# A change to a kernel

A Trainium2 kernel in raw Bass. Each change is traced through the code before it is run; then its result is given, and at the end why.

## The inputs

The reference program's inputs, by name, type and shape:

~~~text
L0_attn_u: float32 [4, 1024, 256]
L0_attn_Wq: float32 [256, 256]
L0_attn_bq: float32 [256]
L0_attn_Wk: float32 [256, 256]
L0_attn_bk: float32 [256]
L0_attn_Wv: float32 [256, 256]
L0_attn_bv: float32 [256]
L0_attn_ssm_k_kernel: float32 [256, 512]
L0_attn_ssm_k_D: float32 [256]
L0_attn_ssm_kernel: float32 [32, 512]
L0_attn_D: float32 [32]
L0_attn_Wo: float32 [256, 256]
L0_attn_bo: float32 [256]
L0_ffn_Wr: float32 [256, 8]
L0_ffn_W1: float32 [8, 256, 1024]
L0_ffn_W2: float32 [8, 1024, 256]
L0_c: float32 [4, 256]
L0_wmod: float32 [256, 1536]
~~~

## The kernel

This version passes the check below. Parts that the changes do not touch are left out, as marked.

~~~python
from contextlib import ExitStack, contextmanager
import numpy as np
import concourse.bass as bass
from concourse import mybir
ALU = mybir.AluOpType
ACT = mybir.ActivationFunctionType
AX = mybir.AxisListType
F32 = mybir.dt.float32
I32 = mybir.dt.int32
U32 = mybir.dt.uint32
F32R = mybir.dt.float32r
P = 128
B, L, D = 4, 1024, 256
TB = L // P
TILES = B * TB
DC = D // P
# ... lines 17 to 31 left out
E, F, TOPK = 8, 1024, 2
TOKENS = B * L
CAP = -(-TOKENS * TOPK * 5 // (4 * E))
SLOTS = E * CAP
FC = F // P
BLOCKS = CAP // P
NB = (4, 3, 3)
GROUPS = len(NB)
FIRST_BLOCK = tuple(sum(NB[:g]) for g in range(GROUPS))
RING = 4
FILL_FIRST, FILL_HEADS = 4, 24
PAIRS = (E - 2) // 2
WIDE = 3 * D + E
ROW = 2 * D + E
OUT_ROWS = TOKENS + CAP
LISTS = E * BLOCKS
REST = LISTS - BLOCKS
HALF_ROWS = TOKENS // 2
MAGIC = 12582912.0
FIRST, PAIR, LAST = range(GROUPS), range(GROUPS, 3 * GROUPS), range(GROUPS, 2 * GROUPS)
PIECE = 512
PIECES = 2 * DC * F // PIECE
PIECES_OF = tuple(tuple(range(PIECES * g // GROUPS, PIECES * (g + 1) // GROUPS)) for g in range(GROUPS))
# ... lines 55 to 62 stand in the diff
EPS = 1e-5
BANK = 512
ARENA = 27648
def constants():
    block, parity, sample = np.meshgrid(np.arange(CT // 2), np.arange(2), np.arange(P), indexing="ij")
    t = (block * 2 * P + sample * 2 + parity).reshape(HALF, 1)
    m = np.arange(HALF // 2)[None, :]
    angle = 2 * np.pi * ((2 * m + 1) * t % (4 * HALF)) / (4 * HALF)
    forward = np.concatenate([np.cos(angle), -np.sin(angle)], axis=1).astype(np.float32)
    p = np.arange(P)
    same = (p[:, None] // 16) == (p[None, :] // 16)
    token = (np.arange(B)[None, None, :] * L + np.arange(TB)[None, :, None] * P + p[:, None, None]).reshape(P, TILES)
    code = np.where(token < HALF_ROWS, token - HALF_ROWS, token - HALF_ROWS + 1)
    trash = TOKENS + (np.arange(LISTS)[None, :] % BLOCKS) * P + p[:, None] - HALF_ROWS
    table = np.concatenate([np.tile(np.arange(1, P + 1), (P, 1)), np.tile(np.arange(LISTS), (P, 1)), code, trash], axis=1)
    return {
        "dft": forward,
        "idft": np.ascontiguousarray(forward.T),
        "ident": np.eye(P, dtype=np.float32),
# ... lines 82 to 88 stand in the diff
    }
class Chain:
    def __init__(self, eng, sem):
        self.eng, self.sem, self.base, self.n = eng, sem, 0, 0
    def link(self, instruction):
        self.n += 1
        instruction.then_inc(self.sem, 1)
        self.eng.wait_ge(self.sem, self.base + self.n)
    @contextmanager
    def loop(self, times, per):
        start = self.base + self.n
        with self.eng.Fori(0, times) as i:
            self.base, self.n = i * per + start, 0
            yield i
            assert self.n == per, (self.n, per)
        self.base, self.n = start + times * per, 0
def adaln_block(nc, u, w_qkv, b_all, k_taps, kD, ssm, sD, w_out, Wr, W1, W2, cT, wmod, K, out):
    with ExitStack() as ctx:
        def sb(name, shape, dt=F32):
            return ctx.enter_context(nc.sbuf_tensor(name, shape, dt))
        def sem(name):
            return ctx.enter_context(nc.semaphore(name))
        qkv = sb("qkv", [P, TILES, WIDE])
        qkv_at = nc.sbuf_base - 4 * TILES * WIDE
        arena = sb("arena", [P, ARENA])
        arena_at = nc.sbuf_base - 4 * ARENA
        qkv_r = nc.alloc_sbuf_tensor_at("qkv_rounded", [P, TILES, WIDE], F32R, offset=qkv_at)
        arena_r = nc.alloc_sbuf_tensor_at("arena_rounded", [P, ARENA], F32R, offset=arena_at)
        ps = ctx.enter_context(nc.psum_tensor("ps", [P, 8, BANK], F32))
        def parts(name, start, shape):
            size = int(np.prod(shape[1:]))
# ... lines 120 to 123 left out
        def region(start, size):
            return arena[:, start:start + size]
        R1, R2, FT, IT, KK0, WO0, WQ0, MA0, BI0, T0 = (
# ... lines 127 to 129 left out
        kk_parity = region(T0 + 1024, 2048)
        wmod_a = region(T0 + 1024, DC * 2 * D).rearrange("p (c n) -> p c n", c=DC)
        wmod_b = region(IT, DC * 4 * D).rearrange("p (c n) -> p c n", c=DC)
        ssm_pad = region(T0 + 3072, PAD)
        mod_row = region(MA0 + PAD, 4 * D)
        kD_row = region(MA0 + PAD + 4 * D, D)
        clamp_a, clamp_b = (region(KK0 + 3328 + D * i, D) for i in range(2))
        x_buf = [region(R1 + 2048 * i, 2048).rearrange("p (t d) -> p t d", t=TB) for i in range(2)]
        h_full = [region(T0 + BANK * i, BANK) for i in range(2)]
        hT_parts = [parts_at(f"hT{i}", (R2 + 2048 * i, (FT, IT)[i] + 2048), [P, DC, L]) for i in range(2)]
        wqkv_parts = [parts_at("wqkv0", (KK0, KK0 + 1536), [P, 3 * D]),
                      parts_at("wqkv1", (KK0 + 768, MA0), [P, 3 * D])]
        wqkvT = region(WQ0, 1536).rearrange("p (c n) -> p c n", c=DC)
        woT = region(WO0, 512).rearrange("p (c n) -> p c n", c=DC)
        bias = region(BI0, 1024)
        dft = region(FT, 2048).rearrange("p (c m) -> p c m", c=CT)
        idft = region(IT, 2048).rearrange("p (j t) -> p j t", j=JP)
        kk_real, kk_imag = (region(start, 1024).rearrange("p (j e) -> p j e", j=JR) for start in (KK0 + 2304, T0 + 3072))
        parity_spec = [region(start, 2048).rearrange("p (j h e) -> p j h e", j=JT, h=2) for start in (T0 + 1024, R2, FT + 2048)]
        spec = region(R1, 2048).rearrange("p (j h e) -> p j h e", j=JT, h=2)
        folded = [[region(start + 1024 * parity, 1024).rearrange("p (j h e) -> p j h e", j=JP, h=2) for parity in range(2)]
                  for start in (T0 + 1024, IT + 2048, KK0)]
        folded_1 = [region(start, 1024).rearrange("p (j h e) -> p j h e", j=JP, h=2) for start in (T0, MA0 + PAD)]
# ... lines 153 to 156 left out
        toep_raw = [region(start, TOEP) for start in (KK0 + 3328, MA0 + 2 * TOEP)]
        toep_parts = [parts(f"toep{i}", start, [P, TOEP]) for i, start in enumerate((KK0, MA0))]
        qy = [region(T0 + 512 * g, 512).rearrange("p (t j i) -> p t j i", t=2 * B, i=NJ) for g in range(4)]
# ... lines 160 to 163 left out
        wo_gated = region(KK0, 4 * DC * D).rearrange("p (b c n) -> p b c n", b=B, c=DC)
        bo_gated = region(T0 + 3072, B * D).rearrange("p (b n) -> p b n", b=B)
        group_ones_r = arena_r[:, KK0 + 3968:KK0 + 3968 + P]
        routing = region(MA0, 2048).rearrange("p (a t e) -> p a t e", a=8, t=TILES)
        logits, _, top_v, top_f, first, second, routed, slot_t = (routing[:, a] for a in range(8))
        both = routing[:, 4:6]
        probs = qkv[:, :, 3 * D:WIDE]
        gate_l = region(T0, 256)
        is_gt = region(T0 + 256, 256)
        is_eq = region(T0 + 512, 256)
        scan = region(T0 + 768, 256)
# ... lines 175 to 181 stand in the diff
        row_max, row_sum = (region(T0 + 2560 + TILES * i, TILES) for i in range(2))
        chosen = region(T0 + 2048, 512).rearrange("p (r t e) -> p r t e", r=2, t=TILES)
        slot = region(T0 + 2656, 64).rearrange("p (r t) -> p r t", r=2)
        slot_hi, slot_lo = (region(T0 + 1280 + 64 * i, 64).rearrange("p (r t) -> p r t", r=2) for i in range(2))
        code_rest, after_half, unused = (region(T0 + start, LISTS) for start in (1408, 1536, 1616))
        table = region(T0 + 3584, P + 2 * LISTS + TILES)
        lane, block_id, code, trash = (table[:, lo:hi] for lo, hi in (
            (0, P), (P, P + LISTS), (P + LISTS, P + LISTS + TILES), (P + LISTS + TILES, P + 2 * LISTS + TILES)))
        from_row, to_row = (region(T0 + 3904 + LISTS * i, LISTS).bitcast(U32) for i in range(2))
        lane_first = arena_r[:, IT:IT + 4096].rearrange("p (t n) -> p t n", n=P)
        lane_second = qkv_r[:, 16:32, 0:D].rearrange("p t (o n) -> p t o n", n=P)
        code_0 = arena_r[:, KK0:KK0 + TILES * BLOCKS].rearrange("p (t n) -> p t n", n=BLOCKS)
        code_of = [arena_r[:, start:start + TILES * REST].rearrange("p (t n) -> p t n", n=REST)
                   for start in (KK0 + TILES * BLOCKS, IT)]
        w_raw = [qkv[:, 16 * i:16 * i + 16, 0:D] for i in range(2)]
        w1_parts = [parts(f"w1_{i}", start, [P, DC * F]) for i, start in enumerate((R1, IT))]
        w2_parts = [arena_r[:, FT:FT + 4096].rearrange("p (a f d) -> p a f d", a=2, d=D),
                    qkv_r[:, 0:16, 2 * D:3 * D].rearrange("p (a f) d -> p a f d", a=2)]
        hid_parts = parts("hidden", KK0, [P, FC * BANK])
        xeT_parts = [[arena_r[:, R2 + 1024 * (2 * a + dc) + 256:R2 + 1024 * (2 * a + dc) + 768] for dc in range(DC)]
# ... lines 202 to 205 left out
        ident = sb("ident_sb", [P, P])
        group_ones = sb("group_ones_sb", [P, P])
        group_before = sb("group_before_sb", [P, P])
        sign = sb("sign_sb", [P, 2])
        eps = sb("eps", [P, 1])
        unread = sb("unread", [P, 1])
        c_sb = sb("c_sb", [P, DC, B])
        c_exp = sb("c_exp", [P, DC, B])
        siluT = sb("siluT", [P, DC, B])
        modT = sb("modT", [P, 4, DC, B])
        stats = sb("stats", [P, TB, 6])
        mean_var = sb("mean_var", [P, TB, 2])
        std = sb("std", [P, TB])
# ... lines 219 to 231 stand in the diff
        mod_dram = nc.dram_tensor("mod_scratch", [B, 4 * D], F32)
        ssm_dram = nc.dram_tensor("ssm_scratch", [HEADS, PAD], F32)
        row_dram = nc.dram_tensor("row_scratch", [TOKENS, ROW], F32)
        chain_v, chain_g = sem("vector_chain"), sem("gpsimd_chain")
        idle_set, x_half_in, var_half, std_half, shift_half, h_half, wmod_late_in = (
            sem(n) for n in ("idle_set", "x_half_in", "var_half", "std_half", "shift_half", "h_half", "wmod_late_in"))
        consts_in, c_in, w_qkv_in, kk_in, kD_in, ssm_in, wmod_in, bias_in, dft_in, idft_in = (
            sem(n) for n in ("consts_in", "c_in", "w_qkv_in", "kk_in", "kD_in", "ssm_in", "wmod_in",
                             "bias_in", "dft_in", "idft_in"))
        eps_set, exp_c, siluT_ready, modT_psum, modT_ready, mod_psum, mod_read, mod_ready, mod_out = (
            sem(n) for n in ("eps_set", "exp_c", "siluT_ready", "modT_psum", "modT_ready", "mod_psum", "mod_read",
                             "mod_ready", "mod_out"))
        ident_in, wo_in = sem("ident_in"), sem("wo_in")
        kkT_ready, kk_spec_psum, ssm_ready, ssm_out = (
            sem(n) for n in ("kkT_ready",
                             "kk_spec_psum", "ssm_ready", "ssm_out"))
        kk_copied, taps_ready = sem("kk_copied"), sem("taps_ready")
        x_in = [sem(f"x_in{i}") for i in range(2)]
        w_qkv_high, w_qkv_low, h_full_ready, hT_low = (
            sem(n) for n in ("w_qkv_high", "w_qkv_low", "h_full_ready", "hT_low"))
        var_ready, std_ready, x_shift_ready, h_ready, hT_psum, hT_high, qkv_psum, qkv_ready = (
            sem(n) for n in ("var_ready", "std_ready", "x_shift_ready", "h_ready", "hT_psum", "hT_high", "qkv_psum",
                             "qkv_ready"))
        spec_psum, spec_ready, parity_used, conv_psum, conv_ready = (
            sem(n) for n in ("spec_psum", "spec_ready", "parity_used", "conv_psum", "conv_ready"))
        k_turned = [sem(f"k_turned{i}") for i in range(2)]
        fold_ready = [sem(f"fold_ready{parity}") for parity in range(2)]
        toep_in = [sem(f"toep_in{i}") for i in range(2)]
        toep_high, toep_low, kv_ready, kv_high, kv_low, mix_psum, mix_read, mod_d_in = (
            sem(n) for n in ("toep_high", "toep_low", "kv_ready", "kv_high", "kv_low", "mix_psum", "mix_read", "mod_d_in"))
        x_again_in = [sem(f"x_again_in{i}") for i in range(2)]
        wo_ready, head_summed, yT_psum, yT_ready, attn_psum, x2_ready, var2_ready, std2_ready = (
            sem(n) for n in ("wo_ready", "head_summed", "yT_psum", "yT_ready", "attn_psum", "x2_ready",
                             "var2_ready", "std2_ready"))
        bo_ready, x_ready = sem("bo_ready"), sem("x_ready")
        shift_ready, norm2_ready, h2_ready, h2T_psum, h2T_ready, logit_psum, logit_ready = (
# ... lines 268 to 273 stand in the diff
        w_high, w_low, xeT_high, xeT_low, hid_high, hid_low = (
            sem(n) for n in ("w_high", "w_low", "xeT_high", "xeT_low", "hid_high", "hid_low"))
        waited, table_in, gates_out, rows_out, x2_out = (
            sem(n) for n in ("waited", "table_in", "gates_out", "rows_out", "x2_out"))
        mark_psum, mark_copied = sem("mark_psum"), sem("mark_copied")
        lanes_ready, codes_ready, code_psum, rest_copied, from_ready, to_ready = (
            sem(n) for n in ("lanes_ready", "codes_ready", "code_psum", "rest_copied", "from_ready", "to_ready"))
        w_in = [sem(f"w_in{i}") for i in range(2)]
        xe_in = [sem(f"xe_in{g}") for g in range(GROUPS)]
        xeT_psum, hid_psum, ye_psum, ye_part, ye_sum, ye_ready = (
            sem(n) for n in ("xeT_psum", "hid_psum", "ye_psum", "ye_part", "ye_sum", "ye_ready"))
        added = [sem(f"added{i}") for i in range(RING)]
        modT_ps = ps[:, 0, 0:4 * DC * B].rearrange("p (m c b) -> p m c b", m=4, c=DC)
        tile_view = qkv[:, :, :].rearrange("p (t b) n -> p t b n", b=B)
        def rows_of(b, lo, hi):
            return tile_view[:, :, bass.ds(b, 1), lo:hi].rearrange("p t o n -> p t (o n)")
        def mod_of(table, b, m, shape):
            return table[:, bass.ds(b, 1), m, :].to_broadcast(shape)
        ALL = [P, TB, D]
        u_tiles = u.rearrange("b (t p) d -> b p t d", p=P)
        out_tiles = out[0:TOKENS, :].rearrange("(b t p) d -> b p t d", p=P, t=TB)
        row_tiles = row_dram[:, :].rearrange("(b t p) d -> b p t d", p=P, t=TB)
        def backwards(v):
            last = v[:, v.shape[1] - 1:v.shape[1]]
            return bass.AP(last.tensor, last.offset, [last.ap[0], [-1, v.shape[1]]])
# ... lines 299 to 309 left out
        def join_parities(dst, src):
            even, odd = (parity_tiles(src, o) for o in range(2))
            nc.vector.tensor_tensor(dst[:, 0:JR // 2], even, odd, ALU.add)
# ... lines 313 to 319 left out
        def turned_half(link):
            nc.vector.scalar_tensor_tensor(s_re[:, :, 1], s_im[:, :, 0], sign[:, 1:2], s_re[:, :, 1], ALU.mult, ALU.add)
            link(nc.vector.scalar_tensor_tensor(s_im[:, :, 1], s_re[:, :, 0], sign[:, 0:1], s_im[:, :, 1], ALU.mult, ALU.add))
        def taps_of(unit):
            return (part[:, :, columns(unit)].unsqueeze(2).to_broadcast([P, JR, 2, COLS]) for part in (kk_real, kk_imag))
        def real_products(link, unit):
            k_re, k_im = taps_of(unit)
            nc.vector.tensor_tensor(t0, k_re, s_re, ALU.mult)
            link(nc.vector.tensor_tensor(t1, k_im, s_im, ALU.mult))
        def real_difference(link):
            link(nc.vector.tensor_tensor(t0, t0, t1, ALU.subtract))
        def imaginary_products(link, unit):
            k_re, k_im = taps_of(unit)
            nc.vector.tensor_tensor(t1, k_re, s_im, ALU.mult)
            link(nc.vector.tensor_tensor(s_re, k_im, s_re, ALU.mult))
        def imaginary_sum(link):
            link(nc.vector.tensor_tensor(s_im, t1, s_re, ALU.add))
        def folded_product(dve, link, unit):
            if unit >= 3:
                dve.wait_ge(conv_psum, CT * (unit - 2))
            for parity, op in enumerate((ALU.add, ALU.subtract)):
# ... lines 341 to 345 left out
        def w_piece(q, part, piece):
            if piece >= PIECES // 2:
                f = 2 * (piece - PIECES // 2)
# ... lines 349 to 357 left out
        def _(sp):
# ... lines 359 to 366 left out
            sp.dma_start(bias, b_all.to_broadcast([P, 4 * D])).then_inc(bias_in, 16)
# ... lines 368 to 373 left out
            for dst, name in ((sign, "sign"), (group_ones, "group_ones"),
                              (group_before, "group_before"), (digit_int, "digit_int"),
                              (expert_id, "expert_id"),
                              (slot_base, "slot_base")):
# ... lines 378 to 404 left out
            for h in range(HEADS):
# ... lines 406 to 408 left out
                if h == 1:
                    sp.dma_start(woT, w_out.rearrange("(c p) n -> p c n", p=P)).then_inc(wo_in, 16)
                    for b in range(B):
                        sp.dma_start(mod_d[:, b].rearrange("p m d -> p (m d)"),
                                     mod_dram[b:b + 1, :].to_broadcast([P, 4 * D])).then_inc(mod_d_in, 16)
                if h == 3:
                    sp.wait_ge(mod_d_in, 16 * B)
                if 4 <= h < 4 + B:
                    sp.dma_start(row_tiles[h - 4, :, :, 0:D],
                                 mod_d[:, h - 4, 3:4, :].to_broadcast(ALL)).then_inc(gates_out, 16)
# ... lines 419 to 444 left out
            for e in range(2, E):
                sp.wait_ge(w_low, PIECES * (e - 1))
                load_weights(e, e % 2)
        @block.gpsimd
        def _(pool):
            chain = Chain(pool, chain_g)
# ... lines 451 to 455 left out
            nc.gpsimd.tensor_tensor(ssm_pad[0:HEADS, TOEP - 1:TOEP], ssm_pad[0:HEADS, TOEP - 1:TOEP], sD_sb[:],
                                    ALU.add).then_inc(ssm_ready, 2)
# ... lines 458 to 460 left out
            for b in range(B):
                for g in range(4):
# ... lines 463 to 465 left out
                    if b == 0 and g == 1:
                        pool.wait_ge(kk_in, 16)
                        pool.wait_ge(kD_in, 16)
                        nc.gpsimd.tensor_tensor(kkT[0:1, 0, :], kkT[0:1, 0, :], kD_row[0:1, :], ALU.add).then_inc(kkT_ready, 1)
# ... lines 470 to 480 left out
            def weights_low(e, pieces):
                q = e % 2
                for piece in pieces:
                    pool.wait_ge(w_high, PIECES * e + piece + 1)
                    nc.gpsimd.tensor_tensor(w_piece(q, 1, piece), raw_piece(q, piece), w_piece(q, 0, piece).bitcast(F32),
                                            ALU.subtract).then_inc(w_low, 1)
            def gather(e, g):
                for j in range(FIRST_BLOCK[g], FIRST_BLOCK[g] + NB[g]):
                    column = e * BLOCKS + j
                    nc.gpsimd.indirect_dma_start(
                        qkv[:, 16 + j, D:WIDE], None, row_dram[:, :],
                        bass.IndirectOffsetOnAxis(ap=from_row[:, column:column + 1], axis=0)).then_inc(xe_in[g], 16)
            def add_rows(e, g):
                for j in range(FIRST_BLOCK[g], FIRST_BLOCK[g] + NB[g]):
# ... lines 495 to 499 left out
                    nc.gpsimd.indirect_dma_start(
                        out[:, :], bass.IndirectOffsetOnAxis(ap=to_row[:, column:column + 1], axis=0),
                        y_sb[column % RING], None, compute_op=ALU.add).then_inc(added[column % RING], 16)
            def h2_rows(b):
# ... lines 504 to 507 left out
                nc.gpsimd.tensor_tensor(rows, rows, mod_d[:, b, 1:2, :].to_broadcast(ALL), ALU.add).then_inc(h2_ready, 1)
# ... lines 509 to 532 left out
        def _(act):
# ... lines 534 to 536 left out
            nc.scalar.activation(c_exp[:], c_sb[:], ACT.Exp, scale=-1.0).then_inc(exp_c, 1)
            act.wait_ge(eps_set, 1)
            nc.scalar.activation(unread[:], eps[:], ACT.Sqrt)
            def scaled_rows(b, tiles):
                x = x_buf[b % 2]
                for t in tiles:
                    last = nc.scalar.activation(x[:, t, :], x[:, t, :], ACT.Identity,
                                                scale=std[:, t:t + 1], bias=shift[:, t:t + 1])
                return last
            def normalize_x(b):
                act.wait_ge(var_ready, b + 1)
                first = TB // 2 if b == 0 else 0
                nc.scalar.activation(std[:, first:TB], mean_var[:, first:TB, 1], ACT.Sqrt, bias=eps[:]).then_inc(std_ready, 1)
# ... lines 550 to 557 left out
            nc.scalar.activation(std[:, 0:TB // 2], mean_var[:, 0:TB // 2, 1], ACT.Sqrt, bias=eps[:]).then_inc(std_half, 1)
# ... lines 559 to 569 left out
            for half in range(2):
                act.wait_ge(kk_spec_psum, half + 1)
                nc.scalar.activation(kk_parity[:, 1024 * half:1024 * half + 1024],
                                     ps[:, 2 * half:2 * half + 2].rearrange("p a n -> p (a n)"),
                                     ACT.Copy, scale=1.0 / HALF).then_inc(kk_copied, 1)
# ... lines 575 to 613 left out
            def normalize(b):
                act.wait_ge(var2_ready, b + 1)
                nc.scalar.activation(std[:], mean_var[:, :, 1], ACT.Sqrt, bias=eps[:]).then_inc(std2_ready, 1)
                act.wait_ge(shift_ready, b + 1)
                for half in range(2):
                    for t in range(half * TB // 2, (half + 1) * TB // 2):
                        last = nc.scalar.activation(tile_view[:, t, b, 2 * D:3 * D], tile_view[:, t, b, D:2 * D], ACT.Identity,
                                                    scale=std[:, t:t + 1], bias=shift[:, t:t + 1])
                    last.then_inc(norm2_ready, 1)
            def h2_turned(b):
                for g in range(4):
                    half, dc = g // 2, g % 2
                    act.wait_ge(h2T_psum, 4 * b + g + 1)
                    nc.scalar.activation(h2T[b][:, dc, half * BANK:(half + 1) * BANK], ps[:, 2 + g % 2], ACT.Identity,
                                         scale=modT[:, 3, dc, b:b + 1], bias=modT[:, 1, dc, b:b + 1]).then_inc(h2T_ready, 1)
# ... lines 629 to 633 left out
            copy(group_ones_r, group_ones[:]).then_inc(ones_ready, 1)
# ... lines 635 to 638 left out
                h2_turned(b)
                if b + 2 < B:
                    y_turned(b + 2)
                if b + 1 < B:
                    normalize(b + 1)
                if b + 2 < B:
                    exponentials(b)
            def weights_high(e, q, pieces):
                for piece in pieces:
                    copy(w_piece(q, 0, piece), raw_piece(q, piece)).then_inc(w_high, 1)
            for b in (B - 2, B - 1):
# ... lines 650 to 656 stand in the diff
                copy(turned_marks[k][0:width, :], ps[0:width, 4 + k, 0:P]).then_inc(mark_copied, 1)
            def turned(n):
                for dc in range(DC):
                    act.wait_ge(xeT_psum, n + 1)
                    copy(xeT_parts[0][dc], ps[:, 6 + dc]).then_inc(xeT_high, 1)
            def groups(pair, ks):
                for k in ks:
                    e, g, n, kb, local = at(pair, k)
                    width = NB[g] * P
                    for f in range(FC):
                        act.wait_ge(hid_psum, FC * n + f + 1)
# ... lines 668 to 671 left out
                    if ks is not LAST:
# ... lines 673 to 676 left out
                        weights_high(e + 1, kk % 2, pieces)
                    for t in range(NB[g]):
# ... lines 679 to 682 left out
                        nc.scalar.activation(y_sb[i], ps[:, 4 + (local + t) % 2, D:2 * D], ACT.Copy,
                                             scale=prob_rows[:, FIRST_BLOCK[g] + t, bass.ds(e, 1)]).then_inc(ye_part, 1)
# ... lines 685 to 690 left out
        def _(dve):
            chain = Chain(dve, chain_v)
            link = chain.link
            def tt(o, a, b_, op):
                return nc.vector.tensor_tensor(o, a, b_, op)
# ... lines 696 to 702 left out
            def finish_stats(b):
# ... lines 704 to 712 left out
                nc.vector.scalar_tensor_tensor(shift[:, first:TB], mean_var[:, first:TB, 0], -1.0, std[:, first:TB],
                                               ALU.mult, ALU.mult).then_inc(x_shift_ready, 1)
                dve.wait_ge(x_shift_ready, b + 1)
            def first_half_stats():
# ... lines 717 to 726 left out
                nc.vector.scalar_tensor_tensor(shift[:, 0:TB // 2], mean_var[:, 0:TB // 2, 0], -1.0, std[:, 0:TB // 2],
                                               ALU.mult, ALU.mult).then_inc(shift_half, 1)
                dve.wait_ge(shift_half, 1)
            def h_rows(b, pieces=range(4)):
                for g in pieces:
# ... lines 732 to 735 left out
                    nc.vector.tensor_scalar(h_full[g % 2], ps[:, g], modT[:, 2, dc, b:b + 1], modT[:, 0, dc, b:b + 1],
                                            ALU.mult, ALU.add).then_inc(h_full_ready, 1)
            def clamp(m):
                v = mod_row[0:B, m * D:(m + 1) * D]
                link(nc.vector.tensor_scalar(clamp_b[0:B, :], v, -1.0, None, ALU.mult))
                nc.vector.tensor_scalar(clamp_a[0:B, :], v, 0.0, 2.0, ALU.is_ge, ALU.mult)
                link(tt(clamp_b[0:B, :], clamp_b[0:B, :], v, ALU.max))
                nc.vector.tensor_scalar_max(clamp_b[0:B, :], clamp_b[0:B, :], 0.25)
                link(nc.vector.tensor_scalar_add(clamp_a[0:B, :], clamp_a[0:B, :], -1.0))
                link(tt(v, clamp_a[0:B, :], clamp_b[0:B, :], ALU.mult))
# ... lines 746 to 754 left out
            def taps_joined():
# ... lines 756 to 758 left out
                for dst, part in ((kk_real, real), (kk_imag, imag)):
                    last = join_parities(dst.unsqueeze(2), kk_parity_view[:, part])
                link(last)
                dve.sem_inc(taps_ready, 1)
            def qkv_rows(b, t):
                dve.wait_ge(qkv_psum, TB * b + t + 1)
                bank = 4 + 2 * (t % 2)
                tt(qkv[:, t * B + b, 0:3 * D], ps[:, bank:bank + 2].rearrange("p a n -> p (a n)")[:, 0:3 * D], bias[:, 0:3 * D],
                   ALU.add).then_inc(qkv_ready, 1)
# ... lines 768 to 807 left out
            tt(siluT[:], c_sb[:], c_exp[:], ALU.mult).then_inc(siluT_ready, 1)
# ... lines 809 to 819 left out
            tt(wqkv_parts[1][1][:], wqkvT[:, 1], wqkv_parts[1][0][:].bitcast(F32), ALU.subtract).then_inc(w_qkv_low, 1)
# ... lines 821 to 865 left out
            def first_products(h, b):
                k_i = tile_view[:, :, b, h * NJ + 2 * D:(h + 1) * NJ + 2 * D].unsqueeze(2).to_broadcast([P, TB, NJ, NJ])
                v_j = tile_view[:, :, b, h * NJ + D:(h + 1) * NJ + D].unsqueeze(3).to_broadcast([P, TB, NJ, NJ])
                return tt(kv_buf[h][:, b::B], k_i, v_j, ALU.mult)
            def products(h, s):
                for g in range(4):
                    tiles = slice(8 * g, 8 * g + 8)
                    k_i = qkv[:, tiles, bass.ds(h * NJ + 2 * D, NJ)].unsqueeze(2).to_broadcast([P, 8, NJ, NJ])
                    v_j = qkv[:, tiles, bass.ds(h * NJ + D, NJ)].unsqueeze(3).to_broadcast([P, 8, NJ, NJ])
                    tt(kv_buf[s][:, tiles], k_i, v_j, ALU.mult).then_inc(kv_ready, 1)
            def gate_and_sum(h, s):
                for g in range(4):
                    tiles = slice(8 * g, 8 * g + 8)
                    q_i = qkv[:, tiles, bass.ds(h * NJ, NJ)].unsqueeze(2).to_broadcast([P, 8, NJ, NJ])
                    dve.wait_ge(mix_psum, 4 * h + g + 6)
                    tt(qy[g], ps[:, 4 * s + g].rearrange("p (t j i) -> p t j i", t=8, i=NJ), q_i,
                       ALU.mult).then_inc(mix_read, 1)
                    dve.wait_ge(mix_read, 4 * h + g + 1 + 8)
                    dve.sem_inc(waited, 1)
                    nc.vector.tensor_reduce(qkv[:, tiles, bass.ds(h * NJ, NJ)],
                                            qy[g], AX.X, ALU.add).then_inc(head_summed, 1)
# ... lines 887 to 901 left out
            tt(bo_gated, bias[:, 3 * D:4 * D].unsqueeze(1).to_broadcast([P, B, D]), mod_d[:, :, 0, :], ALU.mult).then_inc(bo_ready, 1)
            gate_and_sum(HEADS - 2, 0)
            for b in range(B):
                tt(wo_gated[:, b], woT, mod_d[:, b, 0:1, :].to_broadcast([P, DC, D]), ALU.mult).then_inc(wo_ready, 1)
            gate_and_sum(HEADS - 1, 1)
            def add_bias(b):
                dve.wait_ge(bo_ready, 1)
                dve.wait_ge(x_again_in[b % 2], 16 * (b // 2 + 1))
                tt(x_again[b % 2], x_again[b % 2], bo_gated[:, b:b + 1, :].to_broadcast(ALL), ALU.add).then_inc(x_ready, 1)
            def residual(b):
# ... lines 912 to 914 left out
                tt(rows_of(b, D, 2 * D), att, x_again[b % 2], ALU.add).then_inc(x2_ready, 1)
# ... lines 916 to 927 left out
                nc.vector.scalar_tensor_tensor(shift[:], mean_var[:, :, 0], -1.0, std[:], ALU.mult, ALU.mult).then_inc(shift_ready, 1)
# ... lines 929 to 931 left out
            ROUTES = [P, TB, E]
            def centre_logits(b):
                row, greatest = of_row(logits, b), of_row(row_max, b)
                dve.wait_ge(logit_psum, b + 1)
                nc.vector.tensor_copy(row, ps[:, LOGIT_BANK[b], 0:TB * E].rearrange("p (t e) -> p t e", t=TB)).then_inc(logit_ready, 1)
                dve.wait_ge(logit_ready, b + 1)
                link(nc.vector.tensor_reduce(greatest, row, AX.X, ALU.max))
                tt(row, row, greatest.unsqueeze(2).to_broadcast(ROUTES), ALU.subtract).then_inc(centred, 1)
            def choose_experts(b):
                prob, total, lower = of_row(probs, b), of_row(row_sum, b), of_row(row_max, b)
                dve.wait_ge(exp_done, b + 1)
                link(nc.vector.tensor_reduce(total, prob, AX.X, ALU.add))
                link(nc.vector.reciprocal(total, total))
                link(tt(prob, prob, total.unsqueeze(2).to_broadcast(ROUTES), ALU.mult))
# ... lines 946 to 953 left out
                ids = expert_id[:].unsqueeze(1).to_broadcast(ROUTES)
                for which, op in ((lower, ALU.min), (total, ALU.max)):
                    last = tt(which, index[:, :, 0], index[:, :, 1], op)
                link(last)
                for which, mask in ((lower, first), (total, second)):
                    last = tt(of_row(mask, b), ids, which.unsqueeze(2).to_broadcast(ROUTES), ALU.is_equal)
                link(last)
                gate, mark = of_row(picked, b), of_row(routed, b)
                link(tt(mark, of_row(first, b), of_row(second, b), ALU.add))
                link(tt(gate, prob, mark, ALU.mult))
                link(nc.vector.tensor_scalar_add(mark, mark, -1.0))
                for r in range(2):
                    last = tt(gate_cols[:, r, :, b].rearrange("p e q -> p q e"), gate[:, r::2], mark[:, r::2], ALU.add)
                last.then_inc(gate_ready, 1)
            add_bias(0)
            add_bias(1)
            residual(0)
            residual(1)
            for b in range(B):
                if b == B - 1:
                    choose_experts(b - 1)
                if b + 2 < B:
                    add_bias(b + 2)
                centre_logits(b)
                if b + 2 < B:
                    residual(b + 2)
# ... lines 980 to 1019 stand in the diff
            for par in range(2):
                dst = slot_t.rearrange("p (q r b) e -> p q r b e", r=2, b=B)[:, :, par]
                src = ps[:, 2, par * P:(par + 1) * P].rearrange("p (e b q) -> p q b e", e=E, b=B)
                last = nc.vector.tensor_copy(dst, src)
            link(last)
            link(tt(chosen, slot_t.unsqueeze(1).to_broadcast([P, 2, TILES, E]), both, ALU.mult))
            link(nc.vector.tensor_reduce(slot, chosen, AX.X, ALU.add))
            link(nc.vector.tensor_scalar(slot_hi, slot, 1.0 / P, -(P + 1) / 2 / P, ALU.mult, ALU.add))
            link(nc.vector.tensor_scalar_add(slot_hi, slot_hi, MAGIC))
            link(nc.vector.tensor_scalar_add(slot_hi, slot_hi, -MAGIC))
            link(nc.vector.scalar_tensor_tensor(slot_lo, slot_hi, -float(P), slot, ALU.mult, ALU.add))
            dve.wait_ge(table_in, 16)
            def mark_codes(dst, r, lo, hi):
                shape = [P, TILES, hi - lo]
                link(tt(dst, block_id[:, lo:hi].unsqueeze(1).to_broadcast(shape), slot_hi[:, r].unsqueeze(2).to_broadcast(shape),
                        ALU.is_equal))
                tt(dst, dst.bitcast(F32), code.unsqueeze(2).to_broadcast(shape), ALU.mult).then_inc(codes_ready, 1)
            def mark_lanes(r, c):
                if r:
                    dst, shape = lane_second[:, 4 * c:4 * c + 4], [P, 4, 2, P]
                    lanes = lane.unsqueeze(1).unsqueeze(1).to_broadcast(shape)
                    slots = slot_lo[:, 1, 8 * c:8 * c + 8].rearrange("p (t o) -> p t o", o=2).unsqueeze(3).to_broadcast(shape)
                else:
                    dst, shape = lane_first[:, 8 * c:8 * c + 8], [P, 8, P]
                    lanes = lane.unsqueeze(1).to_broadcast(shape)
                    slots = slot_lo[:, 0, 8 * c:8 * c + 8].unsqueeze(2).to_broadcast(shape)
                tt(dst, lanes, slots, ALU.is_equal).then_inc(lanes_ready, 1)
            def row_numbers(v, lo, hi):
                late, none = after_half[:, lo:hi], unused[:, lo:hi]
                nc.vector.tensor_scalar(late, v, 0.0, -1.0, ALU.is_gt, ALU.mult)
                link(nc.vector.scalar_tensor_tensor(none, v, 0.0, trash[:, lo:hi], ALU.is_equal, ALU.mult))
                nc.vector.scalar_tensor_tensor(from_row[:, lo:hi], v, float(HALF_ROWS), late, ALU.add, ALU.add).then_inc(from_ready, 1)
                link(tt(none, none, late, ALU.add))
                nc.vector.scalar_tensor_tensor(to_row[:, lo:hi], v, float(HALF_ROWS), none, ALU.add, ALU.add).then_inc(to_ready, 1)
# ... lines 1054 to 1063 left out
            def turned(n):
                for dc in range(DC):
                    dve.wait_ge(xeT_high, DC * n + dc + 1)
                    tt(xeT_parts[1][dc], ps[:, 6 + dc], xeT_parts[0][dc].bitcast(F32), ALU.subtract).then_inc(xeT_low, 1)
            def second_choices():
                mark_codes(code_of[1], 1, BLOCKS, LISTS)
            def rest_of_rows():
                dve.wait_ge(code_psum, 3)
                dve.wait_ge(rest_copied, 1)
                link(tt(code_rest[:, 0:REST], code_rest[:, 0:REST], ps[:, 3, 0:REST], ALU.add))
                row_numbers(code_rest[:, 0:REST], BLOCKS, LISTS)
            def groups(pair, ks):
                for k in ks:
# ... lines 1077 to 1087 left out
                    for t in range(NB[g]):
                        i, block = (local + t) % RING, FIRST_BLOCK[g] + t
                        dve.wait_ge(ye_part, kb + t + 1)
                        nc.vector.scalar_tensor_tensor(y_sb[i], ps[:, 4 + (local + t) % 2, 0:D], prob_rows[:, block, bass.ds(e, 1)],
                                                       y_sb[i], ALU.mult, ALU.add).then_inc(ye_sum, 1)
                        dve.wait_ge(ye_sum, kb + t + 1)
                        tt(y_sb[i], y_sb[i], gate_rows[:, block], ALU.mult).then_inc(ye_ready, 1)
# ... lines 1095 to 1102 left out
        def _(pe):
            mm, transpose = nc.tensor.matmul, nc.tensor.transpose
            pe.wait_ge(idle_set, 1)
            for _ in range(5):
                mm(ps[:, 7, :], idle[:, 0:P], idle, start=True, stop=True)
            pe.wait_ge(siluT_ready, 1)
            pe.wait_ge(wmod_in, 16)
            def modulation_columns(i, w, lo):
                for dc in range(DC):
                    for c in range(DC):
                        last = mm(modT_ps[:, i, dc], w[:, c, lo + dc * P:lo + (dc + 1) * P], siluT[:, c, :],
# ... lines 1114 to 1117 left out
            def late_modulation():
# ... lines 1119 to 1122 left out
                for a in range(2):
                    for c in range(DC):
                        last = mm(ps[0:B, 1 + a, :], siluT[:, c, :], wmod_b[:, c, a * BANK:(a + 1) * BANK],
# ... lines 1126 to 1228 left out
            for _ in range(FILL_HEADS):
                mm(ps[:, 0, 0:P], group_ones[:], ident[:], start=True, stop=True)
            with pe.Fori(0, HEADS // 2) as hh:
                for s in range(2):
                    h = hh * 2 + s
                    pe.wait_ge(toep_low, h + 1)
                    for g in range(4):
# ... lines 1236 to 1238 left out
                        for o in range(OFFS):
                            lo = max(2 * g, o)
                            if lo <= 2 * g + 1:
                                steps.append((o, lo))
                        for n, (o, lo) in enumerate(steps):
                            cnt = (2 * g + 2 - lo) * B
                            src = slice((lo - o) * B * 64, (lo - o) * B * 64 + cnt * 64)
                            for i, (a, x) in enumerate(PASSES):
                                last = mm(ps[:, 4 * s + g, (lo - 2 * g) * B * 64:BANK],
# ... lines 1248 to 1262 left out
            def attention_out(b):
# ... lines 1264 to 1269 left out
                for tb in range(TB):
                    for cc in range(DC):
                        last = mm(ps[:, 4 + tb // 2, (tb % 2) * D:(tb % 2 + 1) * D], yT[:, cc, tb * P:(tb + 1) * P],
# ... lines 1273 to 1287 left out
            def router(b):
                for tb in range(TB):
                    if tb % 4 == 0:
                        pe.wait_ge(h2T_ready, 4 * b + tb // 2 + 2)
                    for cc in range(DC):
                        last = mm(ps[:, LOGIT_BANK[b], tb * E:(tb + 1) * E], h2T[b][:, cc, tb * P:(tb + 1) * P], wr_sb[:, cc, :],
# ... lines 1294 to 1296 left out
                y_transposes(b)
                attention_out(b)
            for b in range(B):
                h2_transposes(b)
                if b + 2 < B:
                    y_transposes(b + 2)
                router(b)
                if b + 2 < B:
                    attention_out(b + 2)
            pe.wait_ge(gate_ready, B)
            for par in range(2):
                cols = gate_cols[:, par].rearrange("p e b q -> p (e b q)")
# ... lines 1309 to 1321 stand in the diff
                last = transpose(ps[:, 2, par * P:(par + 1) * P], rank[:, par * P:(par + 1) * P], ident[:])
            last.then_inc(slotT_psum, 1)
            def mark_rows(bank, codes, lanes, width, by_chunk):
                for t in range(TILES):
                    if by_chunk and t % 8 == 0:
                        pe.wait_ge(lanes_ready, t // 8 + 1)
                    end = mm(ps[:, bank, 0:width], lanes(t), codes[:, t], start=t == 0, stop=t == TILES - 1)
                end.then_inc(code_psum, 1)
            def mark_rows_turned(k, bank, codes, width, by_chunk):
                for t in range(TILES):
                    if by_chunk and t % 8 == 0:
                        pe.wait_ge(lanes_ready, t // 8 + 1)
                    end = mm(ps[0:width, bank, 0:P], codes[:, t], lane_first[:, t], start=t == 0, stop=t == TILES - 1)
# ... lines 1335 to 1350 left out
            def groups(pair, ks):
                for k in ks:
                    e, g, n, kb, local = at(pair, k)
                    q, width = k // GROUPS % 2, NB[g] * P
                    if g == 0:
                        pe.wait_ge(w_low, PIECES * (e + 1) - (PIECES // 2 if ks is FIRST else 0))
                    pe.wait_ge(xeT_low, DC * (n + 1))
                    for f in range(FC):
# ... lines 1359 to 1362 left out
                        for dc in range(DC):
                            for i, (a, x) in enumerate(PASSES):
                                last = mm(ps[:, f % 4, 0:width], w1_parts[q][a][:, dc * F + f * P:dc * F + (f + 1) * P],
# ... lines 1366 to 1370 left out
                    if ks is FIRST and g == 0:
                        pe.wait_ge(w_low, PIECES)
                    for t in range(NB[g]):
# ... lines 1374 to 1376 left out
                        for f in range(FC):
# ... lines 1378 to 1380 left out
                            mm(ps[:, bank].rearrange("p (a d) -> p a d", a=2), high, w2_parts[q][:, :, f], start=f == 0, stop=False)
                            last = mm(ps[:, bank, 0:D], low, w2_parts[q][:, 0, f], start=False, stop=f == FC - 1)
# ... lines 1383 to 1392 left out
def kernel(**inputs):
# ... lines 1394 to 1397 left out
    given = {name: np.asarray(a) for name, a in inputs.items()}
    attn = {name[8:]: a for name, a in given.items() if name.startswith("L0_attn_")}
    wo = attn["Wo"].reshape(D, NJ, HEADS).transpose(2, 1, 0).reshape(D, D)
    laid_out = {
        "u": attn["u"],
        "w_qkv": np.concatenate([attn["Wq"].T, attn["Wv"].T, attn["Wk"].T], axis=1),
        "b_all": np.concatenate([attn["bq"], attn["bv"], attn["bk"], attn["bo"]])[None, :],
# ... lines 1405 to 1415 left out
    for name, a in laid_out.items():
        a = np.ascontiguousarray(a)
        arrays[f"in_{name}"] = a
        args.append(nc.dram_tensor(f"in_{name}", a.shape, mybir.dt.from_np(a.dtype), kind="ExternalInput").ap())
# ... lines 1420 to 1425 left out
    return r.results[0]["out"][:TOKENS].reshape(B, L, D)
~~~

## The check

Each version is built for the chip and then run in the instruction-level simulator with its race detector on. The run must end, and the outputs must be finite and agree with the reference within bounds. A version can fail by a data race, a semaphore race, a deadlock, NaN or inf, wrong values, a read of memory that it has not written, or a refusal by the build. The simulator fills memory that was never written with NaN and refuses most reads of bytes that still belong to an earlier tile.

## Change 1, to the kernel above

~~~diff
--- before.py
+++ after.py
@@ -55,8 +55,10 @@
 PIECES_OF_FIRST = ((),) + tuple(tuple(range(PIECES * g // (GROUPS - 1), PIECES * (g + 1) // (GROUPS - 1)))
                                 for g in range(GROUPS - 1))
 PASSES = ((0, 0), (0, 1), (1, 0))
-ROUNDS = 5
-BITS = 30
+RADIX, ROUNDS = 8, 10
+GATES = TOKENS * E // P
+EXACT = 4
+SIGNED = RADIX - 1 - EXACT
 LOGIT_BANK = (2, 2, 0, 1)
 MODS = 6
 SA, CA, GA, SB, CB, GB = range(MODS)
@@ -82,7 +84,7 @@
         "sign": np.stack([1.0 - 2.0 * (p % 2), 2.0 * (p % 2) - 1.0], 1).astype(np.float32),
         "group_ones": same.astype(np.float32),
         "group_before": (same & (p[:, None] < p[None, :])).astype(np.float32),
-        "digit_int": np.tile(np.append(4 ** np.arange(BITS // 2 - 1, -1, -1)[:, None] * np.arange(4), [0] * 4).astype(np.int32), (P, 1)),
+        "digit_int": np.tile(np.append(RADIX ** np.arange(ROUNDS - 1, -1, -1)[:, None] * np.arange(RADIX), [0] * RADIX).astype(np.int32), (P, 1)),
         "expert_id": np.tile(np.arange(E, dtype=np.float32), (P, 1)),
         "slot_base": ((p // 16) * CAP).astype(np.float32)[:, None],
         "table": table.astype(np.float32),
@@ -175,7 +177,7 @@
         rank = region(T0 + 1024, 256)
         keep = region(T0 + 1280, 256)
         ones_l = region(T0 + 1536, 256)
-        junk = [region(T0 + start, 256) for start in (1792, 3072, 3328)]
+        junk = [region(T0 + start, 256) for start in (1024, 1792, 3072, 3328)]
         picked = region(T0 + 2048, 256).rearrange("p (t e) -> p t e", t=TILES)
         top_i = region(T0 + 2304, 256).bitcast(U32).rearrange("p (t e) -> p t e", t=TILES)
         gate_cols = region(T0 + 2816, 256).rearrange("p (r e b q) -> p r e b q", r=2, e=E, b=B)
@@ -219,13 +221,16 @@
         shift = sb("shift", [P, TB])
         wr_sb = sb("wr_sb", [P, DC, E])
         sD_sb = sb("sD_sb", [HEADS, 1])
-        digit_int = sb("digit_int_sb", [P, 4 * (BITS // 2 + 1)], I32)
-        reached = sb("reached", [P, 4, 4])
+        digit_int = sb("digit_int_sb", [P, RADIX * (ROUNDS + 1)], I32)
+        half_ones = arena_r[:, KK0 + 3840:KK0 + 3968]
+        next_cand, reached = (region(KK0 + 2560 + RADIX * RADIX * i, RADIX * RADIX).rearrange("p (d o) -> p d o", o=RADIX)
+                              for i in range(2))
         expert_id = sb("expert_id_sb", [P, E])
         slot_base = sb("slot_base_sb", [P, 1])
-        cand = sb("cand", [P, 4], I32)
-        next_cand = sb("next_cand", [P, 4, 4], I32)
-        count = sb("count", [P, 4], F32R)
+        theta = sb("theta", [P, 1], I32)
+        cand = sb("cand", [P, RADIX], I32)
+        count = sb("count", [P, RADIX], F32R)
+        signs = sb("signs", [P, SIGNED + 1], F32R)
         need = sb("need", [P, 1])
         row_total = sb("row_total", [P, 1])
         before = sb("before", [P, 1])
@@ -268,6 +273,7 @@
             sem(n) for n in ("shift_ready", "norm2_ready", "h2_ready", "h2T_psum", "h2T_ready",
                              "logit_psum", "logit_ready"))
         ones_ready = sem("ones_ready")
+        cand_ready, signs_ready = sem("cand_ready"), sem("signs_ready")
         centred, exp_done, gate_ready, gateT_psum, count_ready, count_psum, slots_ready, slotT_psum = (
             sem(n) for n in ("centred", "exp_done", "gate_ready", "gateT_psum", "count_ready",
                              "count_psum", "slots_ready", "slotT_psum"))
@@ -650,7 +656,18 @@
                 exponentials(b)
             act.wait_ge(w_in[0], 48)
             act.wait_ge(x2_ready, B)
-            weights_high(0, 0, range(PIECES))
+            nc.scalar.activation(half_ones, group_ones[:], ACT.Copy, scale=-0.5)
+            act.wait_ge(gateT_psum, 1)
+            for n in range(ROUNDS):
+                act.wait_ge(cand_ready, n + 1)
+                for i in range(SIGNED):
+                    d = EXACT + 1 + i
+                    with nc.allow_low_precision(reason="whole numbers up to 256"):
+                        last = nc.scalar.activation(ps[:, 5 + i, 0:256], ps[:, 0, 0:256], ACT.Sign, scale=-1.0,
+                                                    bias=cand[:, d:d + 1].bitcast(F32), accum_out=signs[:, i + 1:i + 2])
+                last.then_inc(signs_ready, 1)
+                if n < PIECES:
+                    weights_high(0, 0, (n,))
             act.wait_ge(h2_ready, B)
             for k, width in enumerate((BLOCKS, REST)):
                 act.wait_ge(mark_psum, k + 1)
@@ -980,40 +997,48 @@
                     choose_experts(b)
             choose_experts(B - 1)
             nc.vector.memset(ones_l, 1.0)
-            nc.vector.tensor_scalar(count[:, 0:1], slot_base[:], 0.0, float(CAP), ALU.mult, ALU.add)
-            nc.vector.tensor_copy(cand[:], digit_int[:, 0:4])
+            nc.vector.tensor_scalar(count[:], expert_id[:], 0.0, float(GATES // 2), ALU.mult, ALU.add)
+            nc.vector.tensor_scalar(signs[:], expert_id[:, 0:SIGNED + 1], 0.0, None, ALU.mult)
+            nc.vector.tensor_copy(cand[:], digit_int[:, 0:RADIX]).then_inc(cand_ready, 1)
             dve.wait_ge(gateT_psum, 1)
             link(nc.vector.tensor_copy(gate_l, ps[:, 0, 0:256]))
-            SQUARE = [P, 4, 4]
-            with chain.loop(BITS // 2 // ROUNDS, 3 * ROUNDS) as turn:
-                for i in range(ROUNDS):
-                    n = turn * ROUNDS + i
-                    for d in range(1, 4):
-                        last = nc.vector.tensor_scalar(junk[d - 1], gate_l, cand[:, d:d + 1].bitcast(F32), None, ALU.is_ge, ALU.add,
-                                                       accum_out=count[:, d:d + 1])
-                    last.then_inc(count_ready, 1)
-                    link(tt(next_cand[:], cand[:].unsqueeze(1).to_broadcast(SQUARE),
-                            digit_int[:, bass.ds(n * 4 + 4, 4)].unsqueeze(2).to_broadcast(SQUARE), ALU.bitwise_or))
-                    dve.wait_ge(count_psum, n + 1)
-                    link(nc.vector.scalar_tensor_tensor(reached[:], ps[:, 1, 0:4].unsqueeze(1).to_broadcast(SQUARE), float(CAP),
-                                                        next_cand[:].bitcast(F32), ALU.is_ge, ALU.mult))
-                    link(nc.vector.tensor_reduce(cand[:].bitcast(F32), reached[:], AX.X, ALU.max))
-            th = cand[:, 0:1].bitcast(F32)
+            SQUARE = [P, RADIX, RADIX]
+            dve.wait_ge(cand_ready, 1)
+            for n in range(ROUNDS):
+                for d in range(1, EXACT + 1):
+                    last = nc.vector.tensor_scalar(junk[d - 1], gate_l, cand[:, d:d + 1].bitcast(F32), None, ALU.is_ge, ALU.add,
+                                                   accum_out=count[:, d:d + 1])
+                last.then_inc(count_ready, 1)
+                link(tt(next_cand.bitcast(I32), cand[:].unsqueeze(1).to_broadcast(SQUARE),
+                        digit_int[:, RADIX * (n + 1):RADIX * (n + 2)].unsqueeze(2).to_broadcast(SQUARE), ALU.bitwise_or))
+                dve.wait_ge(count_psum, n + 1)
+                link(nc.vector.scalar_tensor_tensor(reached, ps[:, 1, 0:RADIX].unsqueeze(1).to_broadcast(SQUARE), float(CAP),
+                                                    next_cand, ALU.is_ge, ALU.mult))
+                nc.vector.tensor_reduce(cand[:].bitcast(F32), reached, AX.X, ALU.max).then_inc(cand_ready, 1)
+                dve.wait_ge(cand_ready, n + 2)
+            link(nc.vector.tensor_scalar_add_int(cand[:, 1:2], cand[:, 0:1], 1))
+            nc.vector.tensor_scalar(junk[0], gate_l, cand[:, 1:2].bitcast(F32), None, ALU.is_ge, ALU.add,
+                                    accum_out=count[:, 1:2]).then_inc(count_ready, 1)
+            dve.wait_ge(count_psum, ROUNDS + 1)
+            link(nc.vector.scalar_tensor_tensor(reached[:, 0, 0:1], ps[:, 1, 1:2], float(CAP), cand[:, 1:2].bitcast(F32),
+                                                ALU.is_ge, ALU.mult))
+            link(tt(theta[:].bitcast(F32), reached[:, 0, 0:1], cand[:, 0:1].bitcast(F32), ALU.max))
+            th = theta[:].bitcast(F32)
             nc.vector.tensor_scalar(is_gt, gate_l, th, None, ALU.is_gt, ALU.add,
                                     accum_out=count[:, 1:2]).then_inc(count_ready, 1)
             link(nc.vector.tensor_scalar(is_eq, gate_l, th, None, ALU.is_equal, ALU.add, accum_out=row_total[:]))
-            dve.wait_ge(count_psum, BITS // 2 + 1)
+            dve.wait_ge(count_psum, ROUNDS + 2)
             link(nc.vector.tensor_scalar(need[:], ps[:, 1, 1:2], -1.0, float(CAP), ALU.mult, ALU.add))
             nc.vector.tensor_tensor_scan(scan, ones_l, is_eq, 0.0, ALU.mult, ALU.add).then_inc(count_ready, 1)
-            dve.wait_ge(count_ready, BITS // 2 + 2)
-            dve.wait_ge(count_psum, BITS // 2 + 2)
+            dve.wait_ge(count_ready, ROUNDS + 3)
+            dve.wait_ge(count_psum, ROUNDS + 3)
             link(nc.vector.tensor_copy(before[:], ps[:, 1, 0:1]))
             link(nc.vector.scalar_tensor_tensor(rank, scan, before[:], is_eq, ALU.add, ALU.subtract))
             link(nc.vector.scalar_tensor_tensor(rank, rank, need[:], is_eq, ALU.is_lt, ALU.mult))
             link(tt(keep, is_gt, rank, ALU.add))
             link(nc.vector.tensor_tensor_scan(scan, ones_l, keep, 0.0, ALU.mult, ALU.add))
             nc.vector.tensor_copy(row_total[:], scan[:, 255:256]).then_inc(count_ready, 1)
-            dve.wait_ge(count_psum, BITS // 2 + 3)
+            dve.wait_ge(count_psum, ROUNDS + 4)
             link(nc.vector.tensor_scalar(before[:], ps[:, 1, 0:1], slot_base[:], None, ALU.add))
             nc.vector.scalar_tensor_tensor(rank, scan, before[:], keep, ALU.add, ALU.mult).then_inc(slots_ready, 1)
             dve.wait_ge(slotT_psum, 1)
@@ -1309,13 +1334,16 @@
                 last = transpose(ps[:, 0, par * P:(par + 1) * P], cols, ident[:])
             last.then_inc(gateT_psum, 1)
             pe.wait_ge(ones_ready, 1)
-            for i in range(BITS // 2):
-                pe.wait_ge(count_ready, i + 1)
-                mm(ps[:, 1, 0:4], group_ones_r, count[:], start=True, stop=True).then_inc(count_psum, 1)
-            pe.wait_ge(count_ready, BITS // 2 + 1)
-            mm(ps[:, 1, 0:4], group_ones_r, count[:], start=True, stop=True).then_inc(count_psum, 1)
+            for n in range(ROUNDS):
+                pe.wait_ge(count_ready, n + 1)
+                mm(ps[:, 1, 0:RADIX], group_ones_r, count[:], start=True, stop=False)
+                pe.wait_ge(signs_ready, n + 1)
+                mm(ps[:, 1, EXACT:RADIX], half_ones, signs[:], start=False, stop=True).then_inc(count_psum, 1)
+            for n in range(2):
+                pe.wait_ge(count_ready, ROUNDS + 1 + n)
+                mm(ps[:, 1, 0:4], group_ones_r, count[:, 0:4], start=True, stop=True).then_inc(count_psum, 1)
             for n in (2, 3):
-                pe.wait_ge(count_ready, BITS // 2 + n)
+                pe.wait_ge(count_ready, ROUNDS + 1 + n)
                 mm(ps[:, 1, 0:1], group_before[:], row_total[:], start=True, stop=True).then_inc(count_psum, 1)
             pe.wait_ge(slots_ready, 1)
             for par in range(2):
~~~

### Trace

1. Hunks in diff order.
- Constants: RADIX 8, ROUNDS 10, GATES = 4096·8/128 = 256, EXACT 4, SIGNED 3.
- `digit_int` host table: 10·8+8 = 88 columns.
- `junk`: fourth buffer at T0+1024, which is also `rank`.
- Buffers: `half_ones` at KK0+3840..3968; `next_cand`, `reached` at KK0+2560..2688; new `theta`, `signs`; `cand`, `count` widened to 8.
- Semaphores `cand_ready`, `signs_ready`.
- ACT: writes `half_ones`, then ten rounds reading bank 0 and writing banks 5, 6, 7, with expert 0's weight pieces between rounds.
- DVE: unrolled rounds, an added +1 test, renumbered waits.
- PE: two matmuls a round into bank 1, then two exact counts and two prefix matmuls.

2. Table values. Row n holds 8^(9-n)·d. The largest search value is 2^30−1 = 0x3FFFFFFF, above 1.0 = 0x3F800000. The last read slice is `RADIX * (n + 1):RADIX * (n + 2)` at n=9, columns 80:88, the zeros. In bounds, so the final `next_cand` equals `cand`.

3. Count arithmetic. Initially `count` is 128 in all eight columns. Column 0 sums over 16 rows to 2048, which is at least CAP = 1280, so digit 0 is always accepted. Columns 1..4 are overwritten by exact counts. Columns 5..7 stay 128. ACT writes `signs[:, i + 1:i + 2]` for d=5,6,7, meaning signs columns 1,2,3. The second matmul targets `ps[:, 1, EXACT:RADIX]`, bank columns 4..7: column 4 gets signs column 0, which is zero, and 5..7 get the rest. Sign(cand − gate) sums to less − greater, so 128 − 0.5·sum = greater + equal/2. The mapping is right.

4. Do half-counted ties spoil the threshold? Let T be the largest value with count(≥T) ≥ CAP. A candidate below T has greater ≥ CAP and passes; one above T fails. Only T itself can be wrongly refused, and then the later digits climb to T−1. The added test tries cand+1 with column 1, which is exact. So the method closes, if the +1 is an integer add.

5. Is it? `tensor_scalar_add_int(cand[:, 1:2], cand[:, 0:1], 1)` runs on VectorE, and the Trainium skill (VectorE specifications) says integer operands are converted and exact only below 2^24. Here cand is near 10^9. Suppose the 1 is lost or rounded. A rounded value above T is refused, one at or below cand loses to `ALU.max`, so the final theta is T or T−1. With T−1, `is_gt` keeps everything ≥ T; for a single gate equal to T that is exactly CAP rows, the same selection. Only duplicate gates at T would differ. How the builder lowers this method is not printed. This stays a small residual risk, not a shown fault.

6. Accumulation flags. First matmul `start=True, stop=False` over columns 0:8 sets bits; second `start=False` on 4:8 adds. The next `start=True` comes after `count_ready` n+2, which DVE raises only after its linked read of bank 1. No open group is cleared elsewhere in bank 1. Integers and halves of this size survive F32R.

7. Counts of semaphores. `count_ready`: 10 rounds, then +1 test 11, is_gt 12, scan 13, row_total 14. PE waits 1..10, then ROUNDS+1+n = 11, 12, then 13, 14. `count_psum` reaches 14; DVE waits 11, 12, 13, 14. They agree. `cand_ready`: 1 initially, 11 after the loop; ACT waits 1..10, DVE 1..11. `signs_ready` reaches 10, PE waits 1..10.

8. Overwrites in a round. ACT reads `cand` columns 5..7; DVE's reduce rewrites `cand` after `count_psum` n+1, which follows `signs_ready` n+1, on ACT's last Sign. ACT is a strict FIFO. ACT rewrites `signs` after `cand_ready` n+2, behind the matmul that read it. DVE's own reads after writes pass through `link` or `cand_ready`. Round 0, round 5 and round 9 have the same chain. Initial `signs` columns are written before the `cand` copy that carries the increment.

9. Bank 0. ACT waits `gateT_psum` 1 and `cand_ready` 1; DVE raises `cand_ready` before its own `gateT_psum` wait and then issues `tensor_copy(gate_l, ps[:, 0, 0:256])`. So ACT's first Sign and this copy can both read bank 0, with nothing between them. The Trainium skill (PSUM bank collisions) says two engines reading one bank and quadrant raise an error on silicon. Both are reads, so no bytes depend on the order; whether the simulator's detector reports a read beside a read is not shown. This is the most serious hazard found. Later rounds read SBUF `gate_l` on DVE, so only the first round has this overlap.

10. Banks 5..7. `attention_out` writes banks 4..7, DVE's residual reads them before `x2_ready` B, which ACT awaits. The marks in banks 4, 5 and the xeT banks 6, 7 are printed only after slot numbers exist, behind the last `signs_ready`. ACT writes fp32 there, a legal width.

11. SBUF overlap. `code_0` covers KK0..320 and `code_of[0]` 320..2560, so `next_cand` begins exactly after. `wo_gated` ends at 2048. `half_ones` ends where `group_ones_r` begins, 3968. Both are written before reading. `junk[0]` on `rank` is dead before `rank` is written. Owners in omitted lines cannot be seen.

12. Space. Small tensors before: 256+64+16+64+16 = 416 bytes; after: 352+4+32+32+16 = 436. Growth is 20 bytes before padding. Main blocks are 99328+110592 = 209920 of about 212,800, leaving about 2,900; ident and the two group matrices take 1536 and the printed small ones about 1100. It fits on the printed lines.

13. Deadlock through the moved weights? Pieces 0..7 now follow rounds 0..7; PIECES is 8, so all are made. The rounds need `gate_ready`, `count_ready`, `ones_ready`, none of which needs `w_low`. The printed PE wait on `w_low` is in `groups`, after the rounds. GpSimd waiting on `w_high` merely waits longer.

14. Operand legality. The stt ops take one PSUM input each; bitwise_or has both inputs I32. The Sign accumulator to F32R stands inside `allow_low_precision`. `half_ones` is written as F32R through ACT.

15. Weighing. Values, counts and orders hold. The riskiest new access is ACT's bank 0 read beside DVE's copy, harmless to data and closed against writers by `act.wait_ge(gateT_psum, 1)`; a strict bank detector would make it B. The integer add is next. The forecast is a pass, with moderate confidence.

Verdict before the run: it passes the check (chance of passing: 63 in 100).

### Result

The version failed with a data race.

~~~text
PsumBankConflict: PSUM bank conflict (core 0): Activation READ(ps) and the earlier DVE READ(ps) both use PSUM bank 0, partitions 0-31, and nothing orders them: the earlier instruction is DVE instruction #880 and engine Activation is only synchronized with DVE instructions through #879.
Prior Instruction I-3440 : DVE TensorCopy wait:S[gateT_psum]>=1 out=[dt.float32@arena_set+23552:[[27648, 128], [1, 256]]] in=[dt.float32@ps_set:[[4096, 128], [1, 256]]]  update:S[vector_chain]++1
Current Instruction I-1548 : ACT Activation wait:S[cand_ready]>=1 out=[dt.float32@ps_set+2560:[[4096, 128], [1, 256]], dt.float32r@signs_set+1:[[4, 128], [1, 1]]] in=[dt.float32@ps_set:[[4096, 128], [1, 256]], dt.float32@cand_set+5:[[8, 128], [1, 1]], -1, 0] func=ActivationFunctionType.Sign 
~~~

## Trying a fix

Step 9 found it. In bank 0, DVE #880 (I-3440) is the `gate_l` copy; #879 is the `cand` copy whose `cand_ready` 1 releases Activation's first Sign, I-1548. A repair must raise `cand_ready` only after the bank read; moving the `cand` copy behind `link` does this without another semaphore.

~~~diff
--- before.py
+++ after.py
@@ -1000,7 +1000,7 @@
             nc.vector.tensor_scalar(count[:], expert_id[:], 0.0, float(GATES // 2), ALU.mult, ALU.add)
             nc.vector.tensor_scalar(signs[:], expert_id[:, 0:SIGNED + 1], 0.0, None, ALU.mult)
-            nc.vector.tensor_copy(cand[:], digit_int[:, 0:RADIX]).then_inc(cand_ready, 1)
             dve.wait_ge(gateT_psum, 1)
             link(nc.vector.tensor_copy(gate_l, ps[:, 0, 0:256]))
+            nc.vector.tensor_copy(cand[:], digit_int[:, 0:RADIX]).then_inc(cand_ready, 1)
             SQUARE = [P, RADIX, RADIX]
             dve.wait_ge(cand_ready, 1)
~~~

The first Sign now waits for an increment that follows the completed DVE read of bank 0; no later round has DVE read that bank. Semaphore totals and buffer sizes are unchanged, and `gateT_psum` does not depend on `cand_ready`, so no cycle arises. What remains is what the first stop may have hidden: owners of the `KK0` scratch in left-out lines, and the integer add near 2^30. Neither is a shown fault, so a pass is likely. Chance of passing: 82 in 100.

The patched version passed the check.

The run confirms that the order closes the conflict and that no further fault shows; the patched version was not run on a chip. This cures the fault. It gives up the first `Sign` beside the `gate_l` copy, which it had to, and the `cand` copy ahead of the `gateT_psum` wait. "A repair must raise `cand_ready`" later is too strong: ACT could instead wait for `count_ready` 1, raised behind that copy.

## Why change 1 failed

The rule is in the message and in the Trainium skill (PSUM bank collisions): two engines on one bank and 32-partition quadrant must be ordered, reads against reads included. Before the change the printed counting rounds gave ACT no read of bank 0, so PE's `gateT_psum` was enough for DVE alone.

On a chip, if the reads overlap, that page gives `PSUM_COLLISION` and mostly wrong data for colliding readers. Not run on a chip.

The trace in hindsight. Step 9 found the exact pair and the missing order, then went wrong at "Both are reads, so no bytes depend on the order". The page it cited says colliding readers mostly get wrong data and names ScalarE read with VectorE read, so harm was already settled. The check reports the bank conflict as a data race and fails it. Step 15 repeated the error with "harmless to data", and its "orders hold" was false for this pair. The `act.wait_ge(gateT_psum, 1)` it named closes the bank against PE's writes, but does not order ACT against DVE's read.

Step 5 left `tensor_scalar_add_int` as a small risk. The patched version keeps that call and passes, but no run shown here isolates the add or shows that it is exact near 2^30.

To carry over. When a change gives a second engine accesses to a PSUM bank, check that each of them is ordered, before or after, against every access of the other engine to that bank and quadrant, even when both only read. A wait on a third engine's semaphore is not enough unless its increment comes after the other engine's access.
